# A change to a kernel

A Trainium2 kernel in raw Bass. Each change is traced through the code before it is run; then its result is given, and at the end why.

## The inputs

From the reference program:

~~~python
kernel_name = 'mk_adj_preln_d1_adj_r2_ddd8a1'
~~~

The reference program's inputs, by name, type and shape:

~~~text
x: float32 [64, 128, 128]
adj: float32 [64, 128, 128]
L0_gnn_w_se: float32 [3, 128]
L0_gnn_b_se: float32 [3]
L0_gnn_conv1_w: float32 [128, 128, 1]
L0_gnn_bn1_g: float32 [128]
L0_gnn_bn1_b: float32 [128]
L0_gnn_bn1_m: float32 [128]
L0_gnn_bn1_v: float32 [128]
L0_gnn_conv2_w: float32 [128, 128, 17]
L0_gnn_bn2_g: float32 [128]
L0_gnn_bn2_b: float32 [128]
L0_gnn_bn2_m: float32 [128]
L0_gnn_bn2_v: float32 [128]
L0_gnn_w_msg: float32 [128, 128]
L0_gnn_b_msg: float32 [128]
L0_gnn_w_ih: float32 [384, 256]
L0_gnn_b_ih: float32 [384]
L0_gnn_w_hh: float32 [384, 128]
L0_gnn_b_hh: float32 [384]
~~~

## The kernel

This version passes the check below. Parts that the changes do not touch are left out, as marked.

~~~python
from contextlib import ExitStack
import concourse.bass as bass
from concourse import mybir
F32 = mybir.dt.float32
F32R = mybir.dt.float32r
BF16 = mybir.dt.bfloat16
ALU = mybir.AluOpType
ACT = mybir.ActivationFunctionType
AX = mybir.AxisListType
EPS = 1e-5
GB = 4
QUAD = 32
def gnn_block(nc, x, adj, w_se, b_se, conv1_w, bn1_g, bn1_b, bn1_m, bn1_v, conv2_w, bn2_g, bn2_b, bn2_m, bn2_v,
              w_msg, b_msg, w_ih, b_ih, w_hh, b_hh, out):
    NB, N, D = x.shape
    NSE = w_se.shape[0]
    TAPS = conv2_w.shape[2]
    PB = 2 * GB
    NP = NB // PB
    GC = GB * N
    PC = PB * N
    MS = D + NSE + 1
    VN = N // 4
    VOFF = 1
    VPAD = VN + 2
    VW = GB * VN
    VC = 2 * VW
    ctx = ExitStack()
    with ctx:
        def sb(name, shape, dt=F32):
            return ctx.enter_context(nc.sbuf_tensor(name, shape, dt))
        def sem(name):
            return ctx.enter_context(nc.semaphore(name))
        NVEC = 8 + NSE
# ... lines 35 to 43 left out
        N_COL, RZ_COL, HN_COL = 0, D, 3 * D
# ... lines 45 to 48 left out
        PRODUCTS = {"g": (CS, -1, SHIFTS4, 0), "g0": (S1, -1, SHIFTS4, 0), "g1": (S0, 0, SHIFTS5, 1),
# ... lines 50 to 55 left out
        HH = count
        IH, NMAT = HH + 3, HH + 9
        CONV_MATS = HH
# ... lines 59 to 64 left out
        GD_AT, TAPS_AT, NAT_AT = 0, 9 * D, (9 + TAPS) * D
        F1_AT = NAT_AT + TAPS * D
        GRU_AT = F1_AT + 14 * D
        place = sb("place", [128, GRU_AT + 9 * D])
        def rows_at(start, count):
            return place[:, start:start + count * D].rearrange("i (j o) -> i j o", o=D)
# ... lines 71 to 79 left out
        def placed(columns):
            later[0] += columns
            return place[:, later[0] - columns:later[0]]
# ... lines 83 to 125 left out
        banks = [ctx.enter_context(nc.psum_tensor(f"banks{k}", [128, 2 * GC], F32)) for k in range(4)]
        bank = [banks[k // 2][:, k % 2 * GC:(k % 2 + 1) * GC] for k in range(8)]
        B_CA, B_CB, B_R, B_Z, B_HN, B_N, B_F0, B_F1 = range(8)
        B_F = (B_F0, B_F1)
# ... lines 130 to 165 left out
        def wait(eng, s, value):
            if value > 0:
                eng.wait_ge(s, value)
        def half(k):
            return slice(k * GC, (k + 1) * GC)
        def x_count(s):
            return 64 * (s // 4 + 1)
        def x_rows(s, k):
            return x[s * PB + k * GB:s * PB + (k + 1) * GB].rearrange("b (v r) d -> r v b d", r=4)
        def y_rows(s, b):
            return out[s * PB + b].rearrange("(v r) d -> r v d", r=4)
        UNITS = [slice(0, 2), slice(2, 4), slice(4, 6), slice(6, 8)]
        LAST_UNITS = UNITS[:3] + [slice(6, 7), slice(7, 8)]
        def units(s):
            return LAST_UNITS if s == NP - 1 else UNITS
        def unit_count(s, u):
            return len(UNITS) * s + u + 1
        SIDES = [slice(0, 4), slice(4, 8)]
        LAST_SIDES = [slice(0, 4), slice(4, 6), slice(6, 7), slice(7, 8)]
        def sides(s):
            return LAST_SIDES if s == NP - 1 else SIDES
        def side_count(s, i):
            return len(SIDES) * s + i + 1
        def side_units(s, i):
            return unit_count(s, (1, 3)[i] if s < NP - 1 else i + 1)
        def side_before(s, u):
            return side_count(s, 0) if u > 1 else side_count(s - 1, 1)
        def side_slots(s, i):
            graphs = sides(s)[i]
            first = graphs.start % GB
            return slice(first, first + graphs.stop - graphs.start)
        def slots(s, u):
            first = units(s)[u].start % GB
            return slice(first, first + units(s)[u].stop - units(s)[u].start)
        def unit_buf(s, u):
            return n_bufs[units(s)[u].start // GB][:, slots(s, u), :]
        def side_buf(s, i):
            return n_bufs[sides(s)[i].start // GB][:, side_slots(s, i), :]
        def gate_bank(s, b):
            if s == NP - 1 and b >= GB:
                return (B_F0, B_F1, B_R, B_Z)[b - GB]
            return (B_R, B_Z, B_HN, B_N)[b % GB]
        def gate_cols(s, u, first, last):
            graphs = units(s)[u]
            b = gate_bank(s, graphs.start)
            if graphs.stop - graphs.start == 1:
                return bank[b][:, first:last].unsqueeze(1)
            return banks[b // 2][:, :].rearrange("n (g c) -> n g c", g=2)[:, :, first:last]
        def nmp_half(t, k):
            return 0 if k == 0 else 1 + t % 2
        def by_graph(ap):
            return ap.rearrange("p (n b) -> p b n", b=GB)
        def by_node(ap):
            return ap.rearrange("p (b n) -> p n b", b=GB)
        def blocks(first, last):
            return slice((VOFF + first) * GB, (VOFF + last) * GB)
        def twice(ap):
            return ap.unsqueeze(1).broadcast_to([128, 2, VC])
        TAP_GROUPS = (slice(1, 14, 4), slice(3, 16, 4), slice(2, 15, 4), slice(0, 13, 4), slice(16, 17))
        TAP_BANKS = (B_HN, B_N, B_F0, B_F1, B_HN)
        GRU_PARTS = ((HH, B_N), (IH, B_HN), (IH + 3, B_F1))
        SPLITS = {"conv1": (CONV1, bank[B_N][:, 0:D].unsqueeze(1)),
# ... lines 228 to 235 left out
        SPLIT_ORDER = list(SPLITS)
        def splits_until(name):
            return SPLIT_ORDER.index(name) + 1
        PAIRS = [(a, b) for a in range(3) for b in range(3 - a)]
        EMB = NSE + 1
        ONE_SLOT = len(PAIRS) * EMB
        DIST_OPS = 3 + 3 + 1
        MSG_PARTS = ((0, 3), (3, 6), (6, 8))
        def msg_banks(t):
            return ((B_CB, B_R, B_Z), (B_F1, B_CB, B_CA))[t] if t < 2 else (B_R, B_Z, B_HN)
        def conv1_bank(t, k):
            return bank[B_F[k]] if t else bank[(B_CA, B_CB)[k]]
        def nmp_bank(t, k):
            return bank[((B_HN, B_N), (B_CA, B_CB), B_F)[min(t, 2)][k]]
        def dist_banks(t):
            return ((B_Z, B_R), (B_CA, B_CB), (B_R, B_Z))[min(t, 2)]
# ... lines 252 to 254 left out
            def load_x(s, k, phases=range(4)):
                for r in phases:
                    sp.dma_start(x_slots[s % 4][r * VN:(r + 1) * VN, k * GB:(k + 1) * GB, :], x_rows(s, k)[r]
                                 ).then_inc(x_in[s % 4][k], 16)
            def load_adj(s, k):
                src = adj[s * PB + k * GB:s * PB + (k + 1) * GB].rearrange("b (c r) m -> c b (r m)", r=4)
                for i in range(4):
                    sp.dma_start(adj_in[k][i * QUAD:(i + 1) * QUAD, :, 3 - i:3 - i + 4 * N], src
                                 ).then_inc(adj_in_sem[k], 16)
            def store_y(s, b):
                sp.dma_start(y_rows(s, b), x_slots[s % 4][:, b, :]).then_inc(out_done[b // GB], 16)
# ... lines 266 to 287 left out
            def iteration(s):
                if s + 2 < NP:
                    for k in range(2):
                        sp.wait_ge(adjT_ready, 2 * (s + 1) + k + 1)
                        load_adj(s + 2, k)
                if s > 0:
                    for b in range(PB):
                        sp.wait_ge(y_ready, side_count(s - 1, b // GB))
                        store_y(s - 1, b)
                if s > 0 and s + 3 < NP:
                    for k in range(2):
                        sp.wait_ge(out_done[k], 64 * s)
                        load_x(s + 3, k)
# ... lines 301 to 345 left out
        def _(act):
# ... lines 347 to 355 left out
            def weights_high(name):
# ... lines 357 to 359 left out
                elif name in ("g0", "g1"):
                    act.wait_ge(comb_g, 1 if name == "g0" else 2)
                elif name in ("a", "b"):
                    act.wait_ge(comb_f, "ab".index(name) + 1)
                elif name == "g":
                    act.wait_ge(taps_ready_dve, 1)
                else:
                    act.wait_ge(comb_d, 2 * "ab".index(name[0]) + (2 if name[1] == "0" else 1))
                act.activation(w_hi[:, mat:mat + src.shape[1], :], src, ACT.Copy).then_inc(w_hi_ready, 1)
            def taps_out(c):
                act.wait_ge(tapT_done, c + 1)
                group = taps[:, TAP_GROUPS[c], :]
                act.activation(group, bank[TAP_BANKS[c]][:, 0:group.shape[1] * D].rearrange("p (m d) -> p m d", d=D),
                               ACT.Copy).then_inc(taps_ready, 1)
            def x_normed(s, k):
                act.wait_ge(nbias_ready, s + 2)
                wait(act, hT_done, 2 * (s - 1) + k + 1)
                wait(act, msg_done, 3 * s)
                wait(act, hlo_ready, 2 * (s - 1) + k + 1)
                for b in range(k * GB, (k + 1) * GB):
                    act.activation(x_norm[:, b, :], x_slots[s % 4][:, b, :], ACT.Identity, bias=norm_bias[s % 3][:, b:b + 1],
                                   scale=rstd[s % 3][:, b:b + 1]).then_inc(xnorm_ready, 1)
            def h_nodes(s, k):
                if s == 0:
                    act.wait_ge(w_lo_ready, splits_until("b"))
                act.wait_ge(nbias_ready, s + 2 if s else k + 1)
                if s > 0:
                    act.wait_ge(y_ready, side_count(s - 1, k))
                for b in range(k * GB, (k + 1) * GB):
                    act.activation(h_rows[:, b, :], x_slots[s % 4][:, b, :], ACT.Relu, bias=norm_bias[s % 3][:, b:b + 1],
                                   scale=rstd[s % 3][:, b:b + 1]).then_inc(nodes_ready, 1)
            def g_copies():
                act.wait_ge(taps_ready_dve, 2)
                act.activation(g_d[:, 4, :], taps[:, 1, :], ACT.Copy, scale=-1.0).then_inc(comb_gcopy, 1)
                act.activation(g_d[:, 8, :], taps[:, 15, :], ACT.Copy).then_inc(comb_gcopy, 1)
            def tap_copies():
                act.wait_ge(taps_ready, 3)
                act.activation(f_first[0][:, 0, :], taps[:, 0, :], ACT.Copy).then_inc(comb_copy, 1)
                act.activation(f_first[1][:, 8, :], taps[:, 16, :], ACT.Copy).then_inc(comb_copy, 1)
                act.activation(f_d[1][:, 4, :], taps[:, 16, :], ACT.Copy).then_inc(comb_copy, 1)
            def last_tap_copy():
                act.wait_ge(comb_f, 1)
                act.activation(f_d[0][:, 4, :], f_first[0][:, 8, :], ACT.Copy).then_inc(comb_last, 1)
            def h_columns(t, k):
                p = t % 2
                act.wait_ge(hT_done, 2 * t + k + 1)
                act.activation(h_hi[p][:, half(k)], bank[B_F[k]][:, :], ACT.Relu).then_inc(hhi_ready, 1)
                act.activation(h_g[k], bank[B_F[k]][:, :], ACT.Relu).then_inc(hg_ready, 1)
            def h_flat(t, k):
                act.wait_ge(hT_done, 2 * t + k + 1)
                wait(act, h_added, 2 * (t - 1))
                act.activation(h_f[t % 2][:, half(k)].rearrange("p (n b) -> p n b", b=GB), by_node(bank[B_F[k]][:, :]), ACT.Relu
                               ).then_inc(hf_ready, 1)
            def conv1_out(t, k):
                act.wait_ge(conv1_done, 2 * t + k + 1)
                wait(act, a1lo_ready, 2 * t)
                wait(act, sums_ready, 4 * t)
                act.activation(a1_f[:, 0:4, k, blocks(0, VN)].rearrange("p r (v b) -> p r v b", b=GB),
                               conv1_bank(t, k)[:, :].rearrange("p (b r v) -> p r v b", b=GB, r=4), ACT.Relu, bias=bn_shift[:, 0:1], scale=bn_scale[:, 0:1]).then_inc(a1f_ready, 1)
            def a1_high_sums(t):
                wait(act, product_done["b1"], t)
                act.wait_ge(sums_ready, 4 * (t + 1))
                act.activation(a1_hi[:, 4:9, :, blocks(-1, VN)], a1_f[:, 4:9, :, blocks(-1, VN)], ACT.Copy
                               ).then_inc(a1hi_ready, 1)
            def a1_high_phases(t):
                act.wait_ge(a1f_ready, 2 * t + 2)
                wait(act, product_done["b1"], t)
                act.activation(a1_hi[:, 0:4, :, blocks(0, VN)], a1_f[:, 0:4, :, blocks(0, VN)], ACT.Copy
                               ).then_inc(a1hi_ready, 1)
            def message_relu(t):
                act.wait_ge(msb_ready, 3 * (t + 1))
                act.activation(ms_b[:, :, 0:D], ms_b[:, :, 0:D], ACT.Relu).then_inc(msg_ready, 1)
# ... lines 432 to 441 left out
            def edges(t, k):
                act.wait_ge(dist_done, 2 * t + k + 1)
                wait(act, nmp_done, 2 * (t - 1) + k + 1)
                act.activation(edge_m[k][:, :], bank[dist_banks(t)[k]][:, :], ACT.Exp).then_inc(edge_ready, 1)
            def nmp_high(t, k):
                act.wait_ge(nmp_done, 2 * t + k + 1)
                act.activation(nmp_hi[nmp_half(t, k)][:, :], nmp_bank(t, k)[:, :], ACT.Copy).then_inc(nmphi_ready, 1)
            def g_scaled(s):
                act.wait_ge(product_done["g"], s + 1)
                wait(act, t_ready, s)
                if s == 0:
                    act.wait_ge(bn_chain, 6)
                    act.wait_ge(w_lo_ready, splits_until("g1"))
                act.activation(g_s, bank[B_CA][:, 0:VC], ACT.Identity, bias=bn_shift[:, 1:2], scale=bn_scale[:, 1:2]
                               ).then_inc(gs_ready, 1)
            def conv_high(s, k):
                act.wait_ge(convf_ready, 4 * s + 3 + k)
                act.activation(by_node(conv_hi[:, half(k)]), conv_f[:, half(k)].rearrange("p (n b) -> p n b", b=GB), ACT.Relu
                               ).then_inc(convhi_ready, 1)
            def gate_seed(s, b):
                if s == 0 and b == 0:
                    act.wait_ge(gate_bias_ready, 1)
                if b >= GB and s == NP - 1:
                    if b < GB + 2:
                        act.wait_ge(nmplo_ready, 2 * s + 2)
                    else:
                        act.wait_ge(npre_ready, unit_count(s, 0))
                elif b >= GB:
                    act.wait_ge(npre_ready, unit_count(s, (b - GB) // 2))
                elif s == 0:
                    if b < 2:
                        act.wait_ge(edge_ready, 2)
                    else:
                        act.wait_ge(nmplo_ready, b - 1)
                else:
                    act.wait_ge(npre_ready, unit_count(s - 1, 2 + b // 2))
                    if s + 1 < NP and b < 2:
                        act.wait_ge(edge_ready, 2 * (s + 1) + b + 1)
                    if s + 1 < NP and b == 2:
                        act.wait_ge(prime_done, s)
                act.activation(bank[gate_bank(s, b)][:, :], gate_bias[:, :], ACT.Copy).then_inc(seed_ready, 1)
            def gates_rz(s, u):
                act.wait_ge(gru_done, unit_count(s, u))
                wait(act, zn_ready, side_before(s, u))
                act.activation(t_rz[:, slots(s, u), :], gate_cols(s, u, RZ_COL, HN_COL), ACT.Tanh, scale=0.5
                               ).then_inc(rz_ready, 1)
            def gate_n(s, i):
                act.wait_ge(npre_ready, side_units(s, i))
                rows = side_buf(s, i)
                act.activation(rows, rows, ACT.Tanh).then_inc(ngate_ready, 1)
            def first_pair():
# ... lines 493 to 533 left out
                gate_seed(0, 1)
                conv_high(0, 0)
                nmp_high(0, 0)
                nmp_high(0, 1)
                conv_high(0, 1)
                gate_seed(0, 2)
                gate_seed(0, 3)
                h_nodes(0, 0)
                message_relu(1)
                gates_rz(0, 0)
                conv1_out(1, 1)
                gate_seed(0, 4)
                gate_seed(0, 5)
                dist_sides_out(1)
                gates_rz(0, 1)
                gate_seed(0, 6)
                gate_seed(0, 7)
                gate_n(0, 0)
                edges(1, 0)
                edges(1, 1)
                a1_high_sums(1)
                x_normed(2, 0)
                nmp_high(1, 0)
                gates_rz(0, 2)
                nmp_high(1, 1)
                h_columns(2, 0)
                h_columns(2, 1)
                gates_rz(0, 3)
                a1_high_phases(1)
                h_flat(2, 0)
                h_flat(2, 1)
                h_nodes(0, 1)
            def iteration(s):
                t = s + 1
                ahead = t < NP
                if s > 1:
                    gates_rz(s - 1, 3)
                    if ahead:
                        h_columns(t, 0)
                        h_columns(t, 1)
                gate_n(s - 1, 1)
                if s > 1 and ahead:
                    h_flat(t, 0)
                    h_flat(t, 1)
                g_scaled(s)
                if s > 1:
                    h_nodes(s, 0)
                if ahead:
                    conv1_out(t, 0)
                    message_relu(t)
                    conv1_out(t, 1)
                    dist_sides_out(t)
                    edges(t, 0)
                    edges(t, 1)
                for b in range(GB):
                    gate_seed(s, b)
                if not ahead:
                    gate_seed(s, GB)
                    gate_seed(s, GB + 1)
                if s == 1:
                    h_nodes(s, 0)
                else:
                    h_nodes(s, 1)
                conv_high(s, 0)
                conv_high(s, 1)
                if ahead:
                    a1_high_sums(t)
                    a1_high_phases(t)
                gates_rz(s, 0)
                gates_rz(s, 1)
                if ahead:
                    gate_seed(s, GB)
                    gate_seed(s, GB + 1)
                if s == 1:
                    h_nodes(s, 1)
                if s + 2 < NP:
                    x_normed(s + 2, 0)
                gate_seed(s, GB + 2)
                gate_seed(s, GB + 3)
                gate_n(s, 0)
                if ahead:
                    nmp_high(t, 0)
                    nmp_high(t, 1)
                if s + 2 < NP:
                    x_normed(s + 2, 1)
                gates_rz(s, 2)
            first_pair()
            for s in range(1, NP):
                iteration(s)
            gate_n(NP - 1, 1)
            gates_rz(NP - 1, 3)
            gate_n(NP - 1, 2)
            gates_rz(NP - 1, 4)
            gate_n(NP - 1, 3)
            for b, i in ((5, 1), (7, 3)):
                act.wait_ge(y_ready, side_count(NP - 1, i))
                act.dma_start(y_rows(NP - 1, b), x_slots[(NP - 1) % 4][:, b, :]).then_inc(out_done[1], 16)
        @block.vector
        def _(dve):
            dve.memset(a1_f[:, :, :, 0:VOFF * GB], 0.0).then_inc(dve_const, 1)
            dve.memset(a1_f[:, :, :, (VOFF + VN) * GB:VPAD * GB], 0.0).then_inc(dve_const, 1)
            for t in (dist_l, dist_r):
                dve.memset(t[:, :, :], 0.0).then_inc(dve_const, 1)
            dve.memset(dist_lT[:, :, :, :], 0.0).then_inc(dve_const, 1)
            dve.memset(w_ms[:, D + NSE:MS], 0.0).then_inc(dve_const, 1)
            dve.memset(bias_row[:, D + NSE:MS], 0.0).then_inc(dve_const, 1)
            dve.wait_ge(dve_const, 4)
            dve.memset(dist_l[:, :, ONE_SLOT:ONE_SLOT + 3], 1.0).then_inc(dve_const, 1)
            for k, (a, b) in enumerate(PAIRS):
                if b == 0:
                    dve.memset(dist_r[:, :, k * EMB + NSE], -1.0).then_inc(dve_const, 1)
            DVE_CONSTS = 7 + 1 + 3
            def x_stats(s, k):
                dve.wait_ge(x_in[s % 4][k], x_count(s))
                for b in range(k * GB, (k + 1) * GB):
                    dve.bn_stats(stats[:, b, :], x_slots[s % 4][:, b, :]).then_inc(stats_ready, 1)
            def x_moments(i, done, graphs):
                dve.wait_ge(stats_ready, done)
                wait(dve, xnorm_ready, done - graphs.stop)
                even, odd = stats[:, graphs, 1], stats[:, graphs, 4]
                dve.tensor_tensor(halves_sum[:, graphs], even, odd, ALU.add).then_inc(parts_ready, 1)
                dve.tensor_tensor(halves_diff[:, graphs], even, odd, ALU.subtract).then_inc(parts_ready, 1)
                dve.tensor_tensor(sq_sum[:, graphs], stats[:, graphs, 2], stats[:, graphs, 5], ALU.add
                                  ).then_inc(parts_ready, 1)
                dve.wait_ge(parts_ready, 3 * (i + 1))
                dve.tensor_tensor(diff_sq[:, graphs], halves_diff[:, graphs], halves_diff[:, graphs], ALU.mult
                                  ).then_inc(parts2_ready, 1)
                dve.tensor_scalar(sq_mean[:, graphs], sq_sum[:, graphs], 1.0 / D, EPS, ALU.mult, ALU.add
                                  ).then_inc(parts2_ready, 1)
                dve.tensor_scalar(neg_mean[:, graphs], halves_sum[:, graphs], -0.5, None, ALU.mult).then_inc(mean_ready, 1)
                dve.wait_ge(parts2_ready, 2 * (i + 1))
                dve.scalar_tensor_tensor(var_eps[:, graphs], diff_sq[:, graphs], 0.25, sq_mean[:, graphs], ALU.mult,
                                         ALU.add).then_inc(vareps_ready, 1)
            def x_normed(s, k):
                dve.wait_ge(rstd_ready, s + 2 if s else k + 1)
                dve.wait_ge(mean_ready, s + 2 if s else k + 1)
                if s > 0:
                    dve.wait_ge(hT_done, 2 * s)
                    dve.wait_ge(msg_done, 3 * s)
                    dve.wait_ge(xnorm_ready, PB * s + GB * k)
                for b in range(k * GB, (k + 1) * GB):
                    dve.tensor_scalar(x_norm[:, b, :], x_slots[s % 4][:, b, :], neg_mean[:, b:b + 1], rstd[s % 3][:, b:b + 1],
                                      ALU.add, ALU.mult).then_inc(xnorm_ready, 1)
            def h_low(t, k):
                p = t % 2
                dve.wait_ge(hg_ready, 2 * t + k + 1)
                dve.wait_ge(hhi_ready, 2 * t + k + 1)
                dve.tensor_tensor(h_lo[p][:, half(k)], h_g[k], h_hi[p][:, half(k)].bitcast(F32),
                                  ALU.subtract).then_inc(hlo_ready, 1)
            def phase_sums(t):
                dve.wait_ge(a1f_ready, 2 * t + 2)
                wait(dve, a1hi_ready, 2 * t)
                wait(dve, a1lo_ready, 2 * t)
                here, back, ahead = blocks(0, VN), blocks(-1, VN), blocks(0, VN + 1)
                dve.tensor_tensor(a1_f[:, S0, :, here], a1_f[:, 1, :, here], a1_f[:, 2, :, here], ALU.add
                                  ).then_inc(sums_ready, 1)
                dve.tensor_tensor(a1_f[:, S1, :, back], a1_f[:, 3, :, back], a1_f[:, 0, :, ahead], ALU.add
                                  ).then_inc(sums_ready, 1)
                dve.tensor_tensor(a1_f[:, C0:C1 + 1, :, back], a1_f[:, 2:4, :, back], a1_f[:, 0:2, :, ahead], ALU.add
                                  ).then_inc(sums_ready, 1)
                dve.wait_ge(sums_ready, 4 * t + 2)
                dve.tensor_tensor(a1_f[:, CS, :, back], a1_f[:, S0, :, back], a1_f[:, S1, :, back], ALU.add
                                  ).then_inc(sums_ready, 1)
            def a1_low_sums(t):
                dve.wait_ge(a1hi_ready, 2 * t + 1)
                dve.tensor_tensor(a1_lo[:, 4:9, :, blocks(-1, VN)], a1_f[:, 4:9, :, blocks(-1, VN)],
                                  a1_hi[:, 4:9, :, blocks(-1, VN)].bitcast(F32), ALU.subtract).then_inc(a1lo_ready, 1)
            def a1_low_phases(t):
                dve.wait_ge(a1hi_ready, 2 * t + 2)
                dve.tensor_tensor(a1_lo[:, 0:4, :, blocks(0, VN)], a1_f[:, 0:4, :, blocks(0, VN)],
                                  a1_hi[:, 0:4, :, blocks(0, VN)].bitcast(F32), ALU.subtract).then_inc(a1lo_ready, 1)
            def messages(t):
                wait(dve, nmp_done, 2 * t)
                for c, (b0, b1) in enumerate(MSG_PARTS):
                    dve.wait_ge(msg_done, 3 * t + c + 1)
                    dve.tensor_tensor(ms_b[:, b0:b1, :],
                                      bank[msg_banks(t)[c]][:, 0:(b1 - b0) * MS].rearrange("p (b m) -> p b m", m=MS),
                                      bias_row[:, :].unsqueeze(1).broadcast_to([N, b1 - b0, MS]), ALU.add
                                      ).then_inc(msb_ready, 1)
            def dist_sides(t):
                e = ms_b[:, :, D:D + NSE]
                dve.wait_ge(msb_ready, 3 * (t + 1))
                wait(dve, distT_done, t)
                dve.tensor_tensor(s_sq[:, :, :], e, e, ALU.mult).then_inc(ssq_ready, 1)
                dve.tensor_copy(emb[:, :, 0:NSE], e).then_inc(emb_ready, 1)
                dve.wait_ge(ssq_ready, t + 1)
                dve.tensor_reduce(emb[:, :, NSE:EMB], s_sq[:, :, :], AX.X, ALU.add).then_inc(emb_ready, 1)
                dve.wait_ge(emb_ready, 2 * (t + 1))
                dve.tensor_copy(emb_part[:, :, 0, :], emb[:, :, :]).then_inc(part_ready, 1)
                dve.wait_ge(part_ready, 3 * t + 1)
                dve.tensor_tensor(emb_rest[:, :, :], emb[:, :, :], emb_part[:, :, 0, :], ALU.subtract
                                  ).then_inc(rest_ready, 1)
                dve.tensor_copy(dist_l[:, :, 0:3 * EMB].rearrange("n b (k e) -> n b k e", k=3),
                                emb_part[:, :, 0:1, :].broadcast_to([N, PB, 3, EMB])).then_inc(dist_in_ready, 1)
                dve.wait_ge(rest_ready, t + 1)
                dve.tensor_copy(emb_part[:, :, 1, :], emb_rest[:, :, :]).then_inc(part_ready, 1)
                dve.wait_ge(part_ready, 3 * t + 2)
                dve.tensor_tensor(emb_part[:, :, 2, :], emb_rest[:, :, :], emb_part[:, :, 1, :], ALU.subtract
                                  ).then_inc(part_ready, 1)
                dve.tensor_copy(dist_l[:, :, 3 * EMB:5 * EMB].rearrange("n b (k e) -> n b k e", k=2),
                                emb_part[:, :, 1:2, :].broadcast_to([N, PB, 2, EMB])).then_inc(dist_in_ready, 1)
                right = dist_r[:, :, 0:6 * EMB].rearrange("n b (k e) -> n b k e", k=6)
                dve.tensor_scalar(right[:, :, 3:5, 0:NSE], emb_part[:, :, 0:2, 0:NSE], 2.0, None, ALU.mult
                                  ).then_inc(dist_in_ready, 1)
                dve.tensor_scalar(right[:, :, 5, 0:NSE], emb_part[:, :, 0, 0:NSE], 2.0, None, ALU.mult
                                  ).then_inc(dist_in_ready, 1)
                dve.wait_ge(part_ready, 3 * (t + 1))
                dve.tensor_copy(dist_l[:, :, 5 * EMB:6 * EMB], emb_part[:, :, 2, :]).then_inc(dist_in_ready, 1)
                dve.tensor_scalar(right[:, :, 0:3, 0:NSE], emb_part[:, :, :, 0:NSE], 2.0, None, ALU.mult
                                  ).then_inc(dist_in_ready, 1)
                dve.tensor_scalar(dist_r[:, :, ONE_SLOT:ONE_SLOT + 3], emb_part[:, :, :, NSE], -1.0, None, ALU.mult
                                  ).then_inc(dist_in_ready, 1)
            def adj_transposed(t, k):
                dve.wait_ge(adj_in_sem[k], 16 * (N // QUAD) * (t + 1))
                wait(dve, edgem_ready, 2 * (t - 1) + k + 1)
                dve.transpose(adj_T[k][:, :].rearrange("m (b n) -> m b n", b=GB), adj_in[k][:, :, 3:3 + 4 * N:4]
                              ).then_inc(adjT_ready, 1)
            def masked_edges(t, k):
                dve.wait_ge(adjT_ready, 2 * t + k + 1)
                dve.wait_ge(edge_ready, 2 * t + k + 1)
                dve.tensor_tensor(edge_m[k][:, :], adj_T[k][:, :], edge_m[k][:, :], ALU.mult).then_inc(edgem_ready, 1)
            def nmp_low(t, k):
                dve.wait_ge(nmphi_ready, 2 * t + k + 1)
                i = nmp_half(t, k)
                dve.tensor_tensor(nmp_lo[i][:, :], nmp_bank(t, k)[:, :], nmp_hi[i][:, :].bitcast(F32), ALU.subtract
                                  ).then_inc(nmplo_ready, 1)
            def both(ap):
                return ap.rearrange("p (q w) -> p q w", q=2)
            def common_part(s):
                dve.wait_ge(product_done["g1"], s + 1)
                dve.wait_ge(gs_ready, s + 1)
                wait(dve, h_added, 2 * s)
                dve.scalar_tensor_tensor(both(t_sum), both(bank[B_CB][:, :]), bn_scale[:, 1:2], twice(g_s), ALU.mult,
                                         ALU.add).then_inc(t_ready, 1)
            def residual(s, e):
                dve.wait_ge(t_ready, s + 1)
                dve.wait_ge(hf_ready, 2 * s + 2)
                if s == 0:
                    dve.wait_ge(comb_f, 2)
                wait(dve, convf_ready, 4 * (s - 1) + 2 * (e + 1))
                hs = h_f[s % 2][:, :].rearrange("p (k q e w) -> p e q k w", k=2, q=2, e=2)[:, e]
                sums, ts = (ap.rearrange("p (q k w) -> p q k w", q=2, k=2) for ap in (pre[e], t_sum))
                dve.tensor_tensor(sums, ts, hs, ALU.add).then_inc(h_added, 1)
            def parity_part(s, e):
                dve.wait_ge(product_done["ab"[e]], s + 1)
                dve.wait_ge(h_added, 2 * s + e + 1)
                dve.scalar_tensor_tensor(both(pre[e]), twice(bank[B_CA][:, 0:VC]), bn_scale[:, 1:2], both(pre[e]),
                                         ALU.mult, ALU.add).then_inc((a_added, b_added)[e], 1)
            def conv_out(s, e, k):
                dve.wait_ge(product_done[("a1", "b1")[e]], s + 1)
                dve.wait_ge((a_added, b_added)[e], s + 1)
                wait(dve, convlo_ready, 2 * s)
                wait(dve, convhi_ready, 2 * s)
                to = conv_f[:, half(k)].rearrange("p (q e w) -> p e q w", q=2, e=2)[:, e]
                product, rest = (ap.rearrange("p (q k w) -> p k q w", q=2, k=2)[:, k]
                                 for ap in (bank[B_CB][:, :], pre[e]))
                dve.scalar_tensor_tensor(to, product, bn_scale[:, 1:2], rest, ALU.mult, ALU.add
                                         ).then_inc(convf_ready, 1)
            def conv_low(s, k):
                dve.wait_ge(convhi_ready, 2 * s + k + 1)
                low, high = (by_node(ap[:, half(k)]) for ap in (conv_lo, conv_hi))
                flat = conv_f[:, half(k)].rearrange("p (n b) -> p n b", b=GB)
                dve.scalar_tensor_tensor(low, flat, 0.0, high.bitcast(F32), ALU.max, ALU.subtract
                                         ).then_inc(convlo_ready, 1)
            def n_hidden(s, u):
                dve.wait_ge(rz_ready, unit_count(s, u))
                wait(dve, y_ready, side_count(s - 1, 1 if u > 1 else 0))
                dve.scalar_tensor_tensor(unit_buf(s, u), t_rz[:, slots(s, u), 0:D], 1.0,
                                         gate_cols(s, u, HN_COL, GC), ALU.add, ALU.mult).then_inc(hn_ready, 1)
            def n_argument(s, u):
                dve.wait_ge(hn_ready, unit_count(s, u))
                hidden = unit_buf(s, u)
                dve.scalar_tensor_tensor(hidden, hidden, 0.5, gate_cols(s, u, N_COL, N_COL + D), ALU.mult, ALU.add
                                         ).then_inc(npre_ready, 1)
            def n_gate_in(s, u):
                n_hidden(s, u)
                n_argument(s, u)
            def z_times_h(s, i):
                graphs = sides(s)[i]
                dve.wait_ge(rz_ready, side_units(s, i))
                dve.wait_ge(nodes_ready, PB * s + graphs.stop)
                rows = h_rows[:, graphs, :]
                dve.scalar_tensor_tensor(rows, t_rz[:, side_slots(s, i), D:2 * D], 1.0, rows, ALU.add, ALU.mult
                                         ).then_inc(zh_ready, 1)
            def add_x(s, i):
                graphs = sides(s)[i]
                dve.wait_ge(zh_ready, side_count(s, i))
                rows = h_rows[:, graphs, :]
                dve.scalar_tensor_tensor(rows, rows, 0.5, x_slots[s % 4][:, graphs, :], ALU.mult, ALU.add
                                         ).then_inc(zx_ready, 1)
            def z_side(s, i):
                z_times_h(s, i)
                add_x(s, i)
            def z_times_n(s, i):
                dve.wait_ge(ngate_ready, side_count(s, i))
                gate = side_buf(s, i)
                dve.scalar_tensor_tensor(gate, t_rz[:, side_slots(s, i), D:2 * D], 1.0, gate, ALU.subtract, ALU.mult
                                         ).then_inc(zn_ready, 1)
            def result(s, i):
                graphs = sides(s)[i]
                dve.wait_ge(zn_ready, side_count(s, i))
                dve.wait_ge(zx_ready, side_count(s, i))
                dve.scalar_tensor_tensor(x_slots[s % 4][:, graphs, :], side_buf(s, i), -0.5,
                                         h_rows[:, graphs, :], ALU.mult, ALU.add).then_inc(y_ready, 1)
            def n_side(s, i):
                z_times_n(s, i)
                result(s, i)
            def weights_low(name):
                mat, src = SPLITS[name]
                part = slice(mat, mat + src.shape[1])
                dve.wait_ge(w_hi_ready, splits_until(name))
                dve.tensor_tensor(w_lo[:, part, :], src, w_hi[:, part, :].bitcast(F32), ALU.subtract
                                  ).then_inc(w_lo_ready, 1)
            def odd_differences(f):
                dve.wait_ge(taps_ready, 3)
                dve.wait_ge(taps_ready_dve, 2)
                even = taps[:, 2 - 2 * f:17 - 2 * f:2, :]
                dve.tensor_tensor(f_first[f][:, 1 - f:9 - f, :], even, taps[:, 1:16:2, :], ALU.subtract
                                  ).then_inc(comb_f, 1)
            def taps_out(c):
                dve.wait_ge(tapT_done, c + 1)
                group = taps[:, TAP_GROUPS[c], :]
                dve.tensor_copy(group, bank[TAP_BANKS[c]][:, 0:group.shape[1] * D].rearrange("p (m d) -> p m d", d=D)
                                ).then_inc(taps_ready_dve, 1)
            def first_differences():
                dve.wait_ge(taps_ready_dve, 2)
                dve.wait_ge(comb_gcopy, 2)
                dve.tensor_tensor(g_d[:, 0:4, :], taps[:, 3:16:4, :], taps[:, 1:14:4, :], ALU.subtract
                                  ).then_inc(comb_g, 1)
                dve.tensor_tensor(g_d[:, 5:8, :], taps[:, 3:12:4, :], taps[:, 5:14:4, :], ALU.subtract
                                  ).then_inc(comb_g, 1)
# ... lines 865 to 873 left out
            def norm_vectors():
                dve.wait_ge(vecT_done, 1)
                dve.tensor_copy(vcol[:, 0:4], bank[B_R][:, 0:4]).then_inc(vcol_ready, 1)
            def vector_columns():
                dve.wait_ge(vecT_done, 2)
                dve.tensor_copy(vcol[:, 4:NVEC], bank[B_R][:, QUAD + 4:QUAD + NVEC]).then_inc(vcol_ready, 1)
                dve.wait_ge(vcol_ready, 2)
                dve.tensor_copy(w_ms[:, D:D + NSE], vcol[:, 8:NVEC]).then_inc(w_ms_ready, 1)
# ... lines 882 to 890 left out
            def first_pair():
# ... lines 892 to 931 left out
                weights_low("b")
                second_differences(1)
                conv_out(0, 0, 0)
                conv_out(0, 0, 1)
                residual(0, 1)
                weights_low("b0")
                adj_transposed(0, 0)
                weights_low("b1")
                h_low(1, 0)
                masked_edges(0, 0)
                parity_part(0, 1)
                adj_transposed(0, 1)
                masked_edges(0, 1)
                weights_low("gru0")
                weights_low("gru1")
                conv_out(0, 1, 0)
                conv_out(0, 1, 1)
                weights_low("gru2")
                h_low(1, 1)
                nmp_low(0, 0)
                nmp_low(0, 1)
                conv_low(0, 0)
                messages(1)
                conv_low(0, 1)
                dist_sides(1)
                n_gate_in(0, 0)
                phase_sums(1)
                x_stats(2, 0)
                x_stats(2, 1)
                n_gate_in(0, 1)
                x_moments(3, 3 * PB, slice(0, PB))
                adj_transposed(1, 0)
                adj_transposed(1, 1)
                z_times_h(0, 0)
                z_times_n(0, 0)
                masked_edges(1, 0)
                masked_edges(1, 1)
                a1_low_sums(1)
                x_normed(2, 1)
                nmp_low(1, 0)
                n_gate_in(0, 2)
                nmp_low(1, 1)
            def iteration(s):
                t = s + 1
                ahead = t < NP
                if s == 1:
                    h_low(t, 0)
                    h_low(t, 1)
                    n_gate_in(s - 1, 3)
                    a1_low_phases(s)
                    messages(t)
                    common_part(s)
                    dist_sides(t)
                    residual(s, 0)
                    residual(s, 1)
                    parity_part(s, 0)
                    add_x(s - 1, 0)
                else:
                    n_gate_in(s - 1, 3)
                    if ahead:
                        h_low(t, 0)
                        h_low(t, 1)
                    z_side(s - 1, 1)
                    n_side(s - 1, 1)
                    if ahead:
                        messages(t)
                        dist_sides(t)
                    common_part(s)
                    residual(s, 0)
                    residual(s, 1)
                    if ahead:
                        phase_sums(t)
                    parity_part(s, 0)
                    if s + 2 < NP:
                        x_stats(s + 2, 0)
                        x_stats(s + 2, 1)
                conv_out(s, 0, 0)
                conv_out(s, 0, 1)
                if s == 1:
                    result(s - 1, 0)
                if ahead:
                    adj_transposed(t, 0)
                    adj_transposed(t, 1)
                    masked_edges(t, 0)
                    masked_edges(t, 1)
                parity_part(s, 1)
                conv_out(s, 1, 0)
                conv_out(s, 1, 1)
                if 1 < s < NP - 2:
                    x_moments(s + 3, PB * (s + 3), slice(0, PB))
                conv_low(s, 0)
                conv_low(s, 1)
                if s == 1:
                    z_side(s - 1, 1)
                    n_side(s - 1, 1)
                    phase_sums(t)
                elif ahead:
                    a1_low_sums(t)
                n_gate_in(s, 0)
                if s > 1 and ahead:
                    a1_low_phases(t)
                n_gate_in(s, 1)
                if s == 1:
                    x_stats(s + 2, 0)
                    x_stats(s + 2, 1)
                    x_moments(s + 3, PB * (s + 3), slice(0, PB))
                    a1_low_sums(t)
                    a1_low_phases(t)
                z_side(s, 0)
                if ahead:
                    nmp_low(t, 0)
                n_side(s, 0)
                if ahead:
                    nmp_low(t, 1)
                n_gate_in(s, 2)
            first_pair()
            for s in range(1, NP):
                iteration(s)
            last = NP - 1
            z_side(last, 1)
            n_gate_in(last, 3)
            n_side(last, 1)
            z_side(last, 2)
            n_gate_in(last, 4)
            z_side(last, 3)
            n_side(last, 2)
            n_side(last, 3)
        @block.tensor
        def _(pe):
            def split_product(out, mat, hi, lo, start, stop, done=None):
                pe.matmul(out, w_hi[:, mat, :], hi, start=start, stop=False)
                pe.matmul(out, w_hi[:, mat, :], lo, start=False, stop=False)
                final = pe.matmul(out, w_lo[:, mat, :], hi, start=False, stop=stop)
                if done is not None:
                    final.then_inc(done, 1)
            def conv2_product(s, name, first=0, stop=5):
                kind, begin, shifts, side = PRODUCTS[name]
                order = sorted(shifts, key=abs)
                dst = bank[B_CA if len(name) == 1 else B_CB][:, side * VC:(side + 1) * VC]
                dst = dst.rearrange("p (k w) -> p k w", k=2)
                if first == 0:
                    if s == 0:
                        split_done(splits_until(name))
                    if name == "g":
                        pe.wait_ge(a1lo_ready, 2 * s + 1)
                        pe.wait_ge(a1hi_ready, 2 * s + 1)
                        wait(pe, b_added, s)
                        if s == 1:
                            pe.wait_ge(nmplo_ready, 3)
                    elif name == "g0":
                        wait(pe, convf_ready, 4 * s)
                        if s == 0:
                            pe.wait_ge(msb_ready, 1)
                        if s == 1:
                            pe.wait_ge(nmplo_ready, 4)
                    elif name == "a":
                        pe.wait_ge(gs_ready, s + 1)
                    elif name == "a0":
                        pe.wait_ge(a1lo_ready, 2 * s + 2)
                        pe.wait_ge(a1hi_ready, 2 * s + 2)
# ... lines 1092 to 1116 left out
            def conv1(t, k):
# ... lines 1118 to 1125 left out
                split_product(conv1_bank(t, k)[:, :], CONV1, h_hi[p][:, half(k)], h_lo[p][:, half(k)], True, True,
                              conv1_done)
            def messages(t):
                banks = msg_banks(t)
                if t == 0:
                    pe.wait_ge(a1f_ready, 2)
                for c, (b0, b1) in enumerate(MSG_PARTS):
                    pe.wait_ge(hg_ready, 2 * t + 1 + (c > 0 or t == 1))
                    if t == 1 and c > 0:
                        pe.wait_ge(convf_ready, 4)
                        pe.wait_ge(b_added, 1)
                    if t == 1 and c == 0:
                        split_done(splits_until("gru2"))
                    if t > 1:
                        pe.wait_ge(npre_ready, unit_count(t - 2, (2, 2, 3)[c]))
                    for b in range(b0, b1):
                        m = pe.matmul(bank[banks[c]][:, (b - b0) * MS:(b - b0 + 1) * MS],
                                      h_g[b // GB][:, b % GB * N:(b % GB + 1) * N], w_ms[:, :], start=b == b0, stop=True,
                                      skip_group_check=True)
                    m.then_inc(msg_done, 1)
# ... lines 1146 to 1205 left out
            def gru_unit(s, u):
                for b in range(units(s)[u].start, units(s)[u].stop):
                    gru_hidden(s, (b,))
                    gru_conv(s, (b,))
            def conv1_transpose():
                pe.wait_ge(c1_in, 16)
                pe.transpose(bank[B_N][:, 0:D], c1_nat[:, :], ident[:, :]).then_inc(wT_done, 1)
# ... lines 1213 to 1237 left out
            def split_done(count):
                pe.wait_ge(w_hi_ready, count)
                pe.wait_ge(w_lo_ready, count)
            def keep_warm(count):
                for _ in range(count):
                    pe.matmul(bank[B_CA][:, 0:128], ident[:, :], ident[:, :], start=True, stop=True)
# ... lines 1244 to 1304 left out
            def iteration(s):
                t = s + 1
                ahead = t < NP
                if ahead:
                    h_transposes(t, 0)
                    h_transposes(t, 1)
                conv2_product(s, "g")
                conv2_product(s, "g0")
                if ahead:
                    messages(t)
                    conv1(t, 0)
                conv2_product(s, "g1")
                if ahead:
                    conv1(t, 1)
                conv2_product(s, "a")
                conv2_product(s, "a0", 0, 2)
                if ahead:
                    dist_transposes(t)
                conv2_product(s, "a0", 2)
                conv2_product(s, "a1", 0, 3)
                if ahead:
                    distances(t, 0)
                    distances(t, 1)
                    mark_written(t)
                conv2_product(s, "a1", 3)
                conv2_product(s, "b")
                conv2_product(s, "b0")
                conv2_product(s, "b1")
                gru_hidden(s, range(GB))
                gru_conv(s, range(GB))
                if ahead:
                    aggregate(t, 0)
                    aggregate(t, 1)
                for u in range(2, len(units(s))):
                    gru_unit(s, u)
# ... lines 1340 to 1342 left out
INPUTS = ["x", "adj"] + ["L0_gnn_" + n for n in (
    "w_se", "b_se", "conv1_w", "bn1_g", "bn1_b", "bn1_m", "bn1_v", "conv2_w", "bn2_g", "bn2_b", "bn2_m", "bn2_v",
    "w_msg", "b_msg", "w_ih", "b_ih", "w_hh", "b_hh")]
def kernel(**inputs):
# ... lines 1347 to 1351 left out
    for name in INPUTS:
        a = np.ascontiguousarray(inputs[name])
        arrays[f"in_{name}"] = a
        args.append(nc.dram_tensor(f"in_{name}", a.shape, mybir.dt.from_np(a.dtype), kind="ExternalInput").ap())
    out = nc.dram_tensor("out", inputs["x"].shape, F32, kind="ExternalOutput").ap()
# ... lines 1357 to 1359 left out
~~~

## The check

Each version is built for the chip and then run in the instruction-level simulator with its race detector on. The run must end, and the outputs must be finite and agree with the reference within bounds. A version can fail by a data race, a semaphore race, a deadlock, NaN or inf, wrong values, a read of memory that it has not written, or a refusal by the build. The simulator fills memory that was never written with NaN and refuses most reads of bytes that still belong to an earlier tile.

## Change 1, to the kernel above

~~~diff
--- before.py
+++ after.py
@@ -575,6 +575,8 @@
                 if s > 1 and ahead:
                     h_flat(t, 0)
                     h_flat(t, 1)
+                if s == 2:
+                    h_nodes(s - 1, 1)
                 g_scaled(s)
                 if s > 1:
                     h_nodes(s, 0)
@@ -591,31 +593,44 @@
                     gate_seed(s, GB)
                     gate_seed(s, GB + 1)
                 if s == 1:
+                    x_normed(s + 2, 0)
+                    x_normed(s + 2, 1)
+                    conv_high(s, 0)
+                    conv_high(s, 1)
+                    a1_high_sums(t)
+                    gates_rz(s, 0)
+                    gates_rz(s, 1)
+                    gate_seed(s, GB)
+                    gate_seed(s, GB + 1)
+                    nmp_high(t, 0)
+                    gate_seed(s, GB + 2)
+                    gate_seed(s, GB + 3)
+                    nmp_high(t, 1)
+                    gate_n(s, 0)
                     h_nodes(s, 0)
+                    a1_high_phases(t)
                 else:
                     h_nodes(s, 1)
-                conv_high(s, 0)
-                conv_high(s, 1)
-                if ahead:
-                    a1_high_sums(t)
-                    a1_high_phases(t)
-                gates_rz(s, 0)
-                gates_rz(s, 1)
-                if ahead:
-                    gate_seed(s, GB)
-                    gate_seed(s, GB + 1)
-                if s == 1:
-                    h_nodes(s, 1)
-                if s + 2 < NP:
-                    x_normed(s + 2, 0)
-                gate_seed(s, GB + 2)
-                gate_seed(s, GB + 3)
-                gate_n(s, 0)
-                if ahead:
-                    nmp_high(t, 0)
-                    nmp_high(t, 1)
-                if s + 2 < NP:
-                    x_normed(s + 2, 1)
+                    conv_high(s, 0)
+                    conv_high(s, 1)
+                    if ahead:
+                        a1_high_sums(t)
+                        a1_high_phases(t)
+                    gates_rz(s, 0)
+                    gates_rz(s, 1)
+                    if ahead:
+                        gate_seed(s, GB)
+                        gate_seed(s, GB + 1)
+                    if s + 2 < NP:
+                        x_normed(s + 2, 0)
+                    gate_seed(s, GB + 2)
+                    gate_seed(s, GB + 3)
+                    gate_n(s, 0)
+                    if ahead:
+                        nmp_high(t, 0)
+                        nmp_high(t, 1)
+                    if s + 2 < NP:
+                        x_normed(s + 2, 1)
                 gates_rz(s, 2)
             first_pair()
             for s in range(1, NP):
@@ -971,44 +986,72 @@
                 nmp_low(1, 0)
                 n_gate_in(0, 2)
                 nmp_low(1, 1)
+            def second_pair():
+                h_low(2, 0)
+                h_low(2, 1)
+                n_gate_in(0, 3)
+                a1_low_phases(1)
+                messages(2)
+                x_stats(3, 0)
+                x_stats(3, 1)
+                common_part(1)
+                dist_sides(2)
+                residual(1, 0)
+                residual(1, 1)
+                parity_part(1, 0)
+                x_moments(4, 4 * PB, slice(0, PB))
+                z_times_h(0, 1)
+                conv_out(1, 0, 0)
+                conv_out(1, 0, 1)
+                z_times_n(0, 1)
+                phase_sums(2)
+                adj_transposed(2, 0)
+                parity_part(1, 1)
+                conv_out(1, 1, 0)
+                conv_out(1, 1, 1)
+                adj_transposed(2, 1)
+                add_x(0, 0)
+                conv_low(1, 0)
+                conv_low(1, 1)
+                masked_edges(2, 0)
+                masked_edges(2, 1)
+                result(0, 0)
+                n_gate_in(1, 0)
+                n_gate_in(1, 1)
+                a1_low_sums(2)
+                nmp_low(2, 0)
+                nmp_low(2, 1)
+                z_times_h(1, 0)
+                z_times_n(1, 0)
+                a1_low_phases(2)
+                add_x(0, 1)
+                result(0, 1)
+                n_gate_in(1, 2)
+                add_x(1, 0)
+                result(1, 0)
             def iteration(s):
                 t = s + 1
                 ahead = t < NP
-                if s == 1:
+                n_gate_in(s - 1, 3)
+                if ahead:
                     h_low(t, 0)
                     h_low(t, 1)
-                    n_gate_in(s - 1, 3)
-                    a1_low_phases(s)
+                z_side(s - 1, 1)
+                n_side(s - 1, 1)
+                if ahead:
                     messages(t)
-                    common_part(s)
                     dist_sides(t)
-                    residual(s, 0)
-                    residual(s, 1)
-                    parity_part(s, 0)
-                    add_x(s - 1, 0)
-                else:
-                    n_gate_in(s - 1, 3)
-                    if ahead:
-                        h_low(t, 0)
-                        h_low(t, 1)
-                    z_side(s - 1, 1)
-                    n_side(s - 1, 1)
-                    if ahead:
-                        messages(t)
-                        dist_sides(t)
-                    common_part(s)
-                    residual(s, 0)
-                    residual(s, 1)
-                    if ahead:
-                        phase_sums(t)
-                    parity_part(s, 0)
-                    if s + 2 < NP:
-                        x_stats(s + 2, 0)
-                        x_stats(s + 2, 1)
+                common_part(s)
+                residual(s, 0)
+                residual(s, 1)
+                if ahead:
+                    phase_sums(t)
+                parity_part(s, 0)
+                if s + 2 < NP:
+                    x_stats(s + 2, 0)
+                    x_stats(s + 2, 1)
                 conv_out(s, 0, 0)
                 conv_out(s, 0, 1)
-                if s == 1:
-                    result(s - 1, 0)
                 if ahead:
                     adj_transposed(t, 0)
                     adj_transposed(t, 1)
@@ -1017,26 +1060,16 @@
                 parity_part(s, 1)
                 conv_out(s, 1, 0)
                 conv_out(s, 1, 1)
-                if 1 < s < NP - 2:
+                if s + 2 < NP:
                     x_moments(s + 3, PB * (s + 3), slice(0, PB))
                 conv_low(s, 0)
                 conv_low(s, 1)
-                if s == 1:
-                    z_side(s - 1, 1)
-                    n_side(s - 1, 1)
-                    phase_sums(t)
-                elif ahead:
+                if ahead:
                     a1_low_sums(t)
                 n_gate_in(s, 0)
-                if s > 1 and ahead:
+                if ahead:
                     a1_low_phases(t)
                 n_gate_in(s, 1)
-                if s == 1:
-                    x_stats(s + 2, 0)
-                    x_stats(s + 2, 1)
-                    x_moments(s + 3, PB * (s + 3), slice(0, PB))
-                    a1_low_sums(t)
-                    a1_low_phases(t)
                 z_side(s, 0)
                 if ahead:
                     nmp_low(t, 0)
@@ -1045,7 +1078,8 @@
                     nmp_low(t, 1)
                 n_gate_in(s, 2)
             first_pair()
-            for s in range(1, NP):
+            second_pair()
+            for s in range(2, NP):
                 iteration(s)
             last = NP - 1
             z_side(last, 1)
~~~

### Trace

1. Hunks in order.
 - ACT `iteration`, head: at s=2, `h_nodes(1, 1)` is inserted after `h_flat` (`h_rows[4:8]`, `nodes_ready`, `rstd[1]`, `norm_bias[1]`).
 - ACT `iteration`, s=1: both `x_normed(3, ·)` now precede `conv_high`; `nmp_high(2, ·)` interleaves with seeds 4 to 7; `h_nodes(1, 0)` follows `gate_n(1, 0)`; `a1_high_phases(2)` comes late. For s>1 the order is unchanged.
 - DVE: a new `second_pair()` replaces trip s=1 with a new order of the same calls, plus `add_x(1, 0)` and `result(1, 0)` at its end.
 - DVE `iteration`: the s==1 arms go. `1 < s < NP - 2` becomes `s + 2 < NP`, which is the same for s≥2. The loop starts at 2.

2. Is any call lost or doubled on DVE? Old trip 1 held h_low, n_gate_in(0,3), a1_low_phases(1), messages, common_part, dist_sides, two residuals, two parity_parts, four conv_outs, the adjacency and mask pairs, two conv_lows, sides (0,0), (0,1) and (1,0), phase_sums(2), x_stats(3), x_moments(4), a1_low of 2, two nmp_lows and n_gate_in(1, 0..2). All appear once in `second_pair`. On ACT, `h_nodes(1, 1)` leaves trip 1 and appears once in trip 2. The set matches.

3. Counted semaphores need the same order of increments.
 - `zh_ready`: (0,0)=1, (0,1)=2, (1,0)=3.
 - `zn_ready`: (0,0)=1, (0,1)=2, (1,0)=3.
 - `zx_ready` follows add_x(0,0), (0,1), (1,0) = 1, 2, 3; `y_ready` follows result in the same order.
 - `add_x(1, 0)` waits `zh_ready` 3; `result(1, 0)` waits `zn_ready` 3 and `zx_ready` 3.
 - `nodes_ready`: (0,0)=4, (0,1)=8, (1,0)=12, (1,1)=16, then (2,0)=20.
 - `a1hi_ready`: sums(2)=5, phases(2)=6; DVE waits 5 and 6 in that order.
 Every threshold still names its own producer.

4. Does `h_rows` stay safe? `h_nodes(1, 0)` overwrites rows 0:4 after `act.wait_ge(y_ready, side_count(s - 1, k))`, value 1, which is `result(0, 0)`. `h_nodes(1, 1)` waits 2, which is `result(0, 1)`, the last reader of rows 4:8. `z_times_h(1, 0)` waits `nodes_ready` 12, and `z_times_h(1, 1)` waits 16. Closed by those values.

5. Does `t_rz` survive splitting z_times_h from result? `gates_rz(1, 0)` waits `zn_ready` 2. `z_times_h(0, 1)` precedes `z_times_n(0, 1)` on DVE, whose queue the Trainium skill's TensorE page calls strict FIFO. `gates_rz(1, 2)` and `(1, 3)` wait 3, reached by `z_times_n(1, 0)` after `z_times_h(1, 0)`.
 The n buffers: `n_hidden(1, 0)` waits y 1 and `n_hidden(1, 2)` waits y 2; both results are printed earlier on DVE. No stale overwrite appears.

6. `x_moments(4, 32)` now runs before `z_times_h(0, 1)`, which held the `nodes_ready` 8 wait. Pair 3 uses `norm_bias[0]` and `rstd[0]`, which `h_nodes(0, 1)` reads. Can they be overwritten early? DVE has passed `common_part(1)`, with `gs_ready` at least 2. `g_scaled(1)` follows `h_nodes(0, 1)` and `gate_n(0, 1)` on ACT, whose queue the Trainium skill's TensorE page also calls strict FIFO. So the reads precede `vareps_ready`. The body of norm_rstd is left out, so any further wait there is unknown.
 For `neg_mean`, `wait(dve, xnorm_ready, done - graphs.stop)` is 24, the end of pair 2; its ACT half itself waited `nbias_ready` 4, so the pair-2 column work on `neg_mean` is finished.

7. The delayed `h_nodes(1, 1)` reads slot 1, which pair 4 reuses through `x_moments(5, 40)` in DVE trip 2. In that trip `z_side(1, 1)` comes first and waits `nodes_ready` 16. The new moments, and what they feed, come after. This closes.

8. `x_normed(3, ·)` is earlier. It waits `nbias_ready` 5, `hT_done` 5 and 6, `msg_done` 9, `hlo_ready` 5 and 6. The old `x_norm` reader (transposes of pair 2) is covered by `hT_done`.
 Can it block? Its DVE source `x_moments(4)` needs `x_in[3]`, common_part, dist_sides(2), residual and parity(1,0), none of which wait for `conv_high(1)`. `x_stats(3)` needs slot 3, first used by pair 3, and the printed SP trips only load pair 4 onward; its load line is left out. No cycle shows.

9. ACT against DVE in the middle of trip 1.
 - `phase_sums(2)` waits `a1f_ready` 6 (conv1_out(2,1), ahead of the seeds), `a1hi_ready` 4 and `a1lo_ready` 4, the last from `a1_low_phases(1)`.
 - `conv_low(1, k)` waits `convhi_ready` 3 and 4, after x_normed on ACT, whose moments are already issued.
 - `n_gate_in(1, 0)` and `(1, 1)` wait `rz_ready` 5 and 6; `gates_rz` waits `zn_ready` 2, already issued.
 - `a1_low_sums(2)` waits `a1hi_ready` 5. That ACT step waits `sums_ready` 12 and b1 count 2; b1's printed DVE partners come earlier.
 - `gate_seed(1, 4)` and `(1, 5)` wait `npre_ready` 5; `(1, 6)` and `(1, 7)` wait 6. Both come from n_gate_in(1, 0..1), before nmp_low.
 - `nmp_low(2, ·)` waits `nmphi_ready` 5 and 6. PE aggregates pair 2 before `gru_unit(1, 2)`, and masked_edges(2) is ahead on DVE.
 - `z_times_h(1, 0)` waits `h_nodes(1, 0)`, whose y 1 is done; `a1_low_phases(2)` waits `a1hi_ready` 6, right after it on ACT.
 No wait points backward.

10. Boundary to trip 2. ACT: gates_rz(1,2), gates_rz(1,3), h_columns(3), gate_n(1,1), h_flat(3) with `h_added` 4, then `h_nodes(1, 1)`. DVE: n_gate_in(1,2), add_x and result of (1,0), n_gate_in(1,3), h_low(3), z_side(1,1). n_gate_in(1,3) needs `gates_rz(1, 3)`, which needs `zn_ready` 3, already issued. `h_nodes(2, 0)` waits y 3, from result(1,0). The trip runs.

11. SP: `load_adj(3, k)` waits `adjT_ready` 5 and 6. Stores of pair 0 wait y 1 and 2, and `load_x(4)` waits `out_done[k]`. `x_stats(4)` is in DVE trip 2, after all of these. Store order matches result order.

12. PSUM. `nmp_high(2, 0)` reads B_F0 while the seeds write B_R to B_N, which are different banks. `nmp_low(2, 0)` reads B_F0 only after ACT has finished with it, while ACT may read B_F1. h_transposes(3) reuses B_F; its waits are left out. Before the change `xnorm_ready` 32 also implied nmp_high(2), and now it does not; but nmp_low(2) on DVE was never implied by it, so its protection had to lie elsewhere.

13. Forecast: no fault follows from the printed lines. The riskiest access is the earlier reuse of `rstd[0]`/`norm_bias[0]` by pair 3, closed by `dve.wait_ge(gs_ready, s + 1)` in `common_part(1)`. The residual risk is in the hidden waits of h_transposes and the norm steps. A pass is expected.

Verdict before the run: it passes the check (chance of passing: 80 in 100).

### Result

The version passed the check. It also gave the right result on a Trainium2 chip.

## Why change 1 passed

A near version deadlocked:

~~~text
DeadlockException: Deadlock detected!
simulate(): machine quiescent with 26 timeline(s) still parked — deadlock:
  core 0 I-129: parked on SemWait { wait: SyncWait { sync_type: semaphore, id: 203, ant_name: Some("y_ready"), wait_mode: sem_ge_imm, wait_value: Some(1), wait_reg: None }, receive_overhead_ns: 0 }
  core 0 I-1833: parked on SemWait { wait: SyncWait { sync_type: semaphore, id: 203, ant_name: Some("y_ready"), wait_mode: sem_ge_imm, wait_value: Some(1), wait_reg: None }, receive_overhead_ns: 7 }
[cut]
~~~

From that version to this one:

~~~diff
--- before.py
+++ after.py
@@ -1011,12 +1011,12 @@
                 conv_out(1, 1, 1)
                 adj_transposed(2, 1)
+                add_x(0, 0)
                 conv_low(1, 0)
                 conv_low(1, 1)
                 masked_edges(2, 0)
                 masked_edges(2, 1)
+                result(0, 0)
                 n_gate_in(1, 0)
                 n_gate_in(1, 1)
-                add_x(0, 0)
-                result(0, 0)
                 a1_low_sums(2)
                 nmp_low(2, 0)
@@ -1025,7 +1025,7 @@
                 z_times_n(1, 0)
                 a1_low_phases(2)
-                n_gate_in(1, 2)
                 add_x(0, 1)
                 result(0, 1)
+                n_gate_in(1, 2)
                 add_x(1, 0)
                 result(1, 0)
~~~

The easiest place to break is inside DVE's own program. `n_hidden` contains `wait(dve, y_ready, side_count(s - 1, 1 if u > 1 else 0))`: value 1 for `n_gate_in(1, 0)` and `(1, 1)`, value 2 for `(1, 2)`. In the printed pair-0 code the only increment is in `result`, also on DVE. A wait placed ahead of its own queue's producer can never be met; that rule follows from the code, with the skill pages' strict FIFO for VectorE.

Here `result(0, 0)` stands before `n_gate_in(1, 0)`, and `result(0, 1)` before `n_gate_in(1, 2)`. The kernel before the change had `result(s - 1, 0)` and `n_side(s - 1, 1)` ahead of `n_gate_in(s, 0)`.

The near version put `n_gate_in(1, 0)` before `add_x(0, 0)` and `result(0, 0)`. Its message shows two instructions, I-129 and I-1833, parked on `y_ready` at 1. The message names no engine. Likely one is DVE's `n_hidden(1, 0)` and the other SP's `sp.wait_ge(y_ready, side_count(s - 1, b // GB))`. Its `n_gate_in(1, 2)` ahead of `result(0, 1)` is the same fault at value 2, which would sit behind the first block (not run alone).

The trace in hindsight. Step 5 decided it: "`n_hidden(1, 0)` waits y 1 and `n_hidden(1, 2)` waits y 2; both results are printed earlier on DVE." It closed this as a stale-overwrite question, though the same order also prevents the deadlock. Step 9 rechecked `n_gate_in(1, 0)` for `rz_ready` only, and step 13 ranked `rstd[0]` and `norm_bias[0]` reuse as riskiest.

Step 1's "plus `add_x(1, 0)` and `result(1, 0)`" misdescribes the diff: the old trip already made both calls, inside `z_side(s, 0)` and `n_side(s, 0)`, as step 2 counts them.

Steps 6, 8 and 12 left open the norm_rstd body, the slot 3 load and the h_transposes waits. The simulator pass shows no fault from these in that run; the separate chip run gave the right result. Their lines stay unseen.

To carry over. When calls are reordered inside one engine's program, list each call's waits on semaphores which that same engine increments, and check that the producing call still comes first: here `result` before the `n_gate_in` that reuses its buffer.
